# A change to a kernel

A Trainium2 kernel in raw Bass. Each change is traced through the code before it is run; then its result is given, and at the end why.

## The inputs

The reference program's inputs, by name, type and shape:

~~~text
L0_attn_x: float32 [2, 512, 512]
L0_attn_Wq: float32 [512, 512]
L0_attn_Wk: float32 [512, 128]
L0_attn_Wv: float32 [512, 128]
L0_attn_Wo: float32 [512, 512]
L0_ffn_w1q: float32 [1376, 128]
L0_ffn_a1: float32 [2, 512]
L0_ffn_b1: float32 [1376, 2]
L0_ffn_w3q: float32 [1376, 128]
L0_ffn_a3: float32 [2, 512]
L0_ffn_b3: float32 [1376, 2]
L0_ffn_w2q: float32 [512, 344]
L0_ffn_a2: float32 [2, 1376]
L0_ffn_b2: float32 [512, 2]
L1_attn_wq: float32 [512, 4096]
L1_attn_wk: float32 [512, 1024]
L1_attn_wv: float32 [512, 1024]
L1_attn_wo: float32 [4096, 512]
L1_ffn_w_gate_up: float32 [2752, 512]
L1_ffn_w_down: float32 [512, 1376]
~~~

## The kernel

This version passes the check below. Parts that the changes do not touch are left out, as marked.

~~~python
from contextlib import ExitStack
import concourse.bass as bass
from concourse import mybir
F32 = mybir.dt.float32
F32R = mybir.dt.float32r
BF16 = mybir.dt.bfloat16
ALU = mybir.AluOpType
ACT = mybir.ActivationFunctionType
AX_X = mybir.AxisListType.X
P = 128
B, T, D = 2, 512, 512
KT = D // P
NT = B * T // P
QT = T // P
NG, HPG = 8, 4
# ... lines 16 to 25 left out
class LayerNorm:
    RING = 3
    INVERSES = 5
    def __init__(self, nc, m, ctx, name, banks, folded=False, fresh=False, stats=False, first=0, count=NT, ring=RING,
                 row=None, turns=None, wrap=NT, to=None, parted=None):
        sb = lambda n, shape: ctx.enter_context(nc.sbuf_tensor(f"{name}_{n}", shape, F32))
        sem = lambda n: m.once(nc.alloc_semaphore(f"{name}_{n}"))
        self.nc, self.m, self.folded, self.fresh = nc, m, folded, fresh
        self.first, self.count, self.ring, self.wrap = first, count, ring, wrap
        self.parted = parted or [range(first, first + count)]
# ... lines 36 to 40 left out
        self.bank = turns or banks[0:ring]
# ... lines 42 to 60 left out
    def variances(self, dve, part=0):
# ... lines 62 to 74 left out
    def inverses(self, dve, part=0):
# ... lines 76 to 86 left out
        at = (self.first + t) % self.wrap
# ... lines 88 to 96 left out
    def rows(self, dve, t):
# ... lines 98 to 120 left out
    def roots(self, act, part=0):
# ... lines 122 to 168 left out
    at, w = FF_TILES[s % len(FF_TILES)]
# ... lines 170 to 178 left out
def masked_maximum(nc, m, bank, n, to):
    scores = bank[:, 0:n]
    return nc.vector.tensor_tensor_reduce(scores, scores, m.mask_w[:, T - n:T], -1.0, LARGE, ALU.add, ALU.min, to)
def attention1(nc, m, inp, fresh, ahead):
    NS = 3
    S_BANKS = [1, 2, 4, 4]
    S_CUM = [0, 1, 3, 7]
    S_ALL = 11
# ... lines 187 to 192 left out
    LAST = 2 * NG - 1
    with ExitStack() as ctx:
        sb = lambda n, shape, dt=F32: ctx.enter_context(nc.sbuf_tensor(f"a1_{n}", shape, dt))
        ps = lambda n: ctx.enter_context(nc.psum_tensor(f"a1_{n}", [P, 512], F32))
        sem = lambda n: ctx.enter_context(nc.semaphore(f"a1_{n}"))
        next_w = [x.rearrange("p (r n) -> p r n", r=NRAW) for x in m.w_split]
        w_hi, w_lo = (x.rearrange("p (c k n) -> p c k n", c=NC, k=KT) for x in m.w_split)
        wo_hi, wo_lo = sb("wo_hi", [P, HPG, D], F32R), sb("wo_lo", [P, HPG, D], F32R)
# ... lines 201 to 206 left out
        c_hi, c_lo = sb("c_hi", [P, 2, 512], F32R), sb("c_lo", [P, 2, 512], F32R)
        nmax, rsum, rinv = sb("nmax", [P, 2, HPG]), sb("rsum", [P, 2, HPG]), sb("rinv", [P, 2, HPG])
# ... lines 209 to 216 left out
        scored, turned, pt_used, x_made, v_turned, outed = (sem(n) for n in (
            "scored", "turned", "pt_used", "x_made", "v_turned", "outed"))
        maxed, inverted, normed, ring_read, c_ready, rotated, v_ready, added = (
# ... lines 220 to 270 left out
        def _(pe):
# ... lines 272 to 303 left out
            def scores(u, i, bank):
                b, n, per, e = u % 2, (i + 1) * P, HPG // S_BANKS[i], S_ALL * u + S_CUM[i] + bank
# ... lines 306 to 451 left out
        def _(dve):
            def maxima(u, i, bank):
                per, n, e = HPG // S_BANKS[i], (i + 1) * P, S_ALL * u + S_CUM[i] + bank
                dve.wait_ge(scored, e + 1)
# ... lines 456 to 461 left out
            def normalise(u, i, pair):
                dve.wait_ge(exped, 16 * u + 4 * i + 2 * (pair + 1))
                heads = slice(2 * pair, 2 * pair + 2)
                nc.vector.reciprocal(rinv[:, i % 2, heads], rsum[:, i % 2, heads]).then_inc(inverted, 1)
# ... lines 466 to 475 left out
            def head_low(u, i):
                dve.wait_ge(c_hi_done, QT * u + i + 1)
                nc.vector.tensor_tensor(c_lo[:, i % 2, :], cbank[:, :], c_hi[:, i % 2, :].bitcast(F32),
                                        ALU.subtract).then_inc(c_ready, 1)
# ... lines 480 to 602 left out
        def _(act):
            def exponentials(u, i, heads):
                per = HPG // S_BANKS[i]
# ... lines 606 to 623 left out
            def head_high(u, i):
# ... lines 625 to 628 left out
                nc.scalar.activation(c_hi[:, i % 2, :], cbank[:, :], ACT.Copy).then_inc(c_hi_done, 1)
# ... lines 630 to 652 left out
            def out_weights_high(g, h):
# ... lines 654 to 657 left out
                nc.scalar.activation(wo_hi[:, h, :], m.raw[:, slot, :], ACT.Copy).then_inc(wo_hi_done, 1)
# ... lines 659 to 766 left out
        def _(pool):
# ... lines 768 to 780 left out
            def out_weights_low(g, h):
                pool.wait_ge(wo_hi_done, HPG * g + h + 1)
                nc.gpsimd.tensor_tensor(wo_lo[:, h, :], m.raw[:, piece(g, NC + h)[0], :],
                                        wo_hi[:, h, :].bitcast(F32), ALU.subtract).then_inc(wo_ready, 1)
# ... lines 785 to 836 left out
def rotate_part(nc, m, t, row, rot_a, rot_b):
    half, heads = HD0 // 2, row.shape[1] // HD0
# ... lines 839 to 849 left out
    at = NG * HPG * HD0
    return nc.gpsimd.tensor_tensor(m.k2[t][:, :, 2, :], rotated[:, at:at + NG * HD0].rearrange("p (g n) -> p g n", n=HD0),
                                   m.k2[t][:, :, 0, :].bitcast(F32), ALU.subtract)
def project0(nc, m, inp, fresh):
    NQ, NKV = NG * HPG, NG
# ... lines 855 to 857 left out
    PARTS = [range(t, t + 2) for t in range(0, NT, 2)]
    w_v = inp["L0_qkv"].rearrange("(k p) n -> p k n", p=P)
    wo_v = inp["L0_attn_Wo"].rearrange("(k p) n -> p k n", p=P)
    with ExitStack() as ctx:
        sb = lambda n, shape, dt=F32: ctx.enter_context(nc.sbuf_tensor(f"p0_{n}", shape, dt))
        ps = lambda n: ctx.enter_context(nc.psum_tensor(f"p0_{n}", [P, 512], F32))
        sem = lambda n: m.once(nc.alloc_semaphore(f"p0_{n}"))
# ... lines 865 to 873 left out
        ln = LayerNorm(nc, m, ctx, "n0", [ps(f"turned{k}") for k in range(LayerNorm.RING)], fresh=fresh, wrap=H0_TILES, to=(m.h0_hi, m.h0_lo),
                       parted=PARTS, row=ln_rows.rearrange("p (r d) -> p r d", d=D))
        loaded, tables = [sem(f"loaded{k}") for k in range(KT)], sem("tables")
        w_hi_done, w_ready, v_read, v_ready, made, q_rotated, k_rotated, summed, hi_done, q_ready, k_ready = (sem(n) for n in (
            "w_hi_done", "w_ready", "v_read", "v_ready", "made", "q_rotated", "k_rotated", "summed", "hi_done", "q_ready", "k_ready"))
        cast, wo_loaded, wo_hi_done, idle_set = sem("cast"), sem("wo_loaded"), sem("wo_hi_done"), sem("idle_set")
        block = ctx.enter_context(nc.Block())
        @block.sync
        def _(sp):
            def load_x(first, count):
                sp.dma_start(m.x[:, first:first + count, :], m.x_in[:, first:first + count, :]).then_inc(m.x_loaded[first], 16)
# ... lines 885 to 888 left out
            sp.dma_start(m.ident[:, :], inp["c_ident"]).then_inc(m.fetched, 16)
# ... lines 890 to 895 left out
            for to, of in ((m.cos0, "c_cos0"), (m.sin0, "c_sin0"), (m.nsin0, "c_nsin0")):
                sp.dma_start(to[:, :, :], inp[of]).then_inc(tables, 16)
            sp.dma_start(m.mask[:, :], inp["c_mask"]).then_inc(m.masks, 16)
            sp.dma_start(m.mask_t[:, :], inp["c_mask_t"]).then_inc(m.masks, 16)
# ... lines 900 to 954 left out
        def _(act):
# ... lines 956 to 965 left out
            def out_weights_high(k):
                act.wait_ge(wo_loaded, 16)
                nc.scalar.activation(m.wo_hi[:, k, :], raw_wo[:, k, :], ACT.Copy).then_inc(wo_hi_done, 1)
# ... lines 969 to 993 left out
        def _(dve):
# ... lines 995 to 1028 left out
            for t in range(NT):
# ... lines 1030 to 1052 left out
                if t == NT - 2:
                    dve.wait_ge(m.masks, 16 * 2)
                    for to, of in ((m.ident_r, m.ident), (m.ident_b, m.ident), (m.mask_b, m.mask), (m.mask_t_b, m.mask_t)):
                        nc.vector.tensor_copy(to[:, :], of[:, :]).then_inc(cast, 1)
        @block.gpsimd
        def _(pool):
# ... lines 1059 to 1061 left out
            for t in range(QT):
                fill(t)
                nc.gpsimd.memset(m.q2[t][:, :, 3, :].bitcast(F32), 0.0)
# ... lines 1065 to 1070 left out
            for t in range(LATE):
# ... lines 1072 to 1078 left out
                if 2 <= t < 2 + KT:
                    k = t - 2
                    pool.wait_ge(wo_hi_done, k + 1)
                    nc.gpsimd.tensor_tensor(m.wo_lo[:, k, :], raw_wo[:, k, :], m.wo_hi[:, k, :].bitcast(F32), ALU.subtract)
def attend0(nc, m, inp):
    NU = B * NG // 2
    PAIRS = NG // 2
    X2 = 2
# ... lines 1087 to 1093 stand in the diff
    LATE_LOW = 1
    VX = X2 * VW
    def weight_at(u, i, x, j):
        return M_ALL * u + i * (i + 1) + X2 * j + x
    def live(u):
        return 0 <= u < NU
    done = m.hand_over()
    with ExitStack() as ctx:
        sb = lambda n, shape, dt=F32: ctx.enter_context(nc.sbuf_tensor(f"a0_{n}", shape, dt))
        ps = lambda n: ctx.enter_context(nc.psum_tensor(f"a0_{n}", [P, 512], F32))
# ... lines 1104 to 1117 stand in the diff
        zeroed = sem("zeroed")
        late_summed, late_hi_done, late_ready = (sem(n) for n in ("late_summed", "late_hi_done", "late_ready"))
        a_cleared, a_hi_done = sem("a_cleared"), sem("a_hi_done")
        next_ln = LayerNorm(nc, m, ctx, "n1a", None, count=QT, ring=1, turns=[None])
        b_raw = head[:, 0:QT, :, :].rearrange("p t h n -> p (t h n)")
        m.a_loaded, m.b_loaded, m.b_hi_done, m.b_ready = (nc.alloc_semaphore(f"f0_{n}") for n in (
            "a_loaded", "b_loaded", "b_hi_done", "b_ready"))
        m.w_loaded = [nc.alloc_semaphore(f"f0_w_loaded{n}") for n in range(2)]
        m.w_hi_done, m.w_ready = nc.alloc_semaphore("f0_w_hi_done"), nc.alloc_semaphore("f0_w_ready")
        m.f_made, m.f_hi_done, m.f_ready, m.a_ready = (nc.alloc_semaphore(f"f0_{n}") for n in (
            "f_made", "f_hi_done", "f_ready", "a_ready"))
        stats_made = sem("stats_made")
# ... lines 1130 to 1137 stand in the diff
        block = ctx.enter_context(nc.Block())
        @block.sync
# ... lines 1140 to 1151 stand in the diff
            emptied = []
            scored_by.clear()
            turned_at.clear()
            def claim_qkbank(reader, value):
                if emptied:
                    pe.wait_ge(*emptied.pop())
                emptied.append((reader, value))
            def claim_score():
                count["score"] += 1
                if count["score"] > NS:
                    pe.wait_ge(score_read, count["score"] - NS)
                return score[(count["score"] - 1) % NS]
            def turn_keys(u):
                if not live(u):
                    return
                bank = qkbank if u else hbank
                if u:
                    claim_qkbank(keys_read, 2 * (u + 1))
                if u == PAIRS:
                    pe.wait_ge(late_ready, 2)
                b, p = u // PAIRS, u % PAIRS
                for r in range(QT):
# ... lines 1174 to 1193 stand in the diff
                per, n = HPG // S_BANKS[i], (i + 1) * P
                out = claim_score()
                if u == 0 and x == 0 and bank == 0:
                    keep_busy(nc, m.ident_b, out, 4 if i == 0 else 3)
                if x == 0 and bank == 0:
                    pe.wait_ge(q_read, QT * u + i + 1)
                    if i == 0:
                        pe.wait_ge(keys_read, 2 * (u + 1))
                        if u == 0:
                            pe.wait_ge(zeroed, 2)
                        if u == 1:
# ... lines 1205 to 1218 stand in the diff
            def turned_scores(u, i, x, j):
                if not live(u):
# ... lines 1221 to 1231 stand in the diff
                                            start=False, stop=True)
                last.then_inc(t_scored, 1)
            def weigh(u, i, x, j):
                if not live(u):
                    return
                mm, first, last = weight_at(u, i, x, j), x == 0 and j == 0, x == 1 and j == i
                pe.wait_ge(p_ready, mm + 1)
                if first and QT * u + i >= 1:
                    pe.wait_ge(c_read, QT * u + i)
                v = m.vw[:, (u // PAIRS) * QT + j, u % PAIRS, :, x:x + 2, :].rearrange("p s c n -> p s (c n)")
                nc.tensor.matmul(cbank[0:VX, :], v[:, 0, :], p_hi[:, mm % NP, :], start=first, stop=False)
                nc.tensor.matmul(cbank[0:VX, :], v[:, 1, :], p_lo[:, mm % NP, :], start=False,
                                 stop=last).then_inc(weighed, 1)
            def turn_back(u, i):
                if not live(u):
                    return
                n = QT * u + i
                pe.wait_ge(c_read, n + 1)
                if n >= 1:
                    pe.wait_ge(head_ready, n)
                for h in range(HPG):
                    last = nc.tensor.transpose(hbank[:, h * VX:(h + 1) * VX], head_t[0:VX, n % 2, h * P:(h + 1) * P],
                                               m.ident[0:VX, 0:VX])
                last.then_inc(backed, 1)
            def turn_tile(t):
                pe.wait_ge(head_ready, QT * (PAIRS * (t // QT + 1) - 1) + t % QT + 1)
                claim_qkbank(c_ready, t + 1)
                for k in range(KT):
                    heads = slice(k * P // HD0, (k + 1) * P // HD0)
                    last = nc.tensor.transpose(qkbank[:, k * P:(k + 1) * P],
                                               head[:, t, heads, :].rearrange("p h n -> p (h n)"), m.ident[:, :])
                last.then_inc(c_turned, 1)
            def project_tile(t):
                out = claim_score()
                if t == QT:
# ... lines 1267 to 1275 stand in the diff
                pe.wait_ge(next_ln.row_ready, t + 1)
                out = claim_score()
                for k in range(KT):
                    last = nc.tensor.transpose(out[:, k * P:(k + 1) * P], next_ln.row[:, 0, k * P:(k + 1) * P], m.ident[:, :])
                last.then_inc(scored, 1)
                turned_at[t] = (out, count["score"])
            turn_keys(0)
# ... lines 1283 to 1289 stand in the diff
                if u:
                    turn_keys(u)
                turn_back(u - 1, 1)
                weigh(u - 1, 2, 0, 0)
                weigh(u - 1, 2, 1, 0)
# ... lines 1295 to 1311 stand in the diff
                    turn_rows(2)
                    turn_tile(QT + 1)
# ... lines 1314 to 1320 stand in the diff
                weigh(u - 1, 3, 0, 0)
                scores(u, 2, 0, 0)
                scores(u, 2, 0, 1)
                if first is not None:
                    turn_tile(first)
                scores(u, 2, 0, 2)
                weigh(u - 1, 3, 1, 0)
                weigh(u - 1, 3, 0, 1)
# ... lines 1329 to 1335 stand in the diff
                    project_tile(QT + 1)
                    turn_rows(3)
# ... lines 1338 to 1344 stand in the diff
                    turn_tile(first + 1)
                if tail:
                    turn_tile(QT + 2)
                weigh(u - 1, 3, 0, 2)
                turned_scores(u, 0, 1, 0)
                scores(u, 3, 0, 0)
                scores(u, 3, 0, 1)
# ... lines 1352 to 1362 stand in the diff
                turned_scores(u, 1, 0, 1)
                turned_scores(u, 1, 1, 1)
# ... lines 1365 to 1368 left out
                turned_scores(u, 2, 0, 0)
                scores(u, 3, 1, 1)
                weigh(u, 0, 1, 0)
# ... lines 1372 to 1378 stand in the diff
                turned_scores(u, 2, 0, 1)
                turn_back(u, 0)
                weigh(u, 1, 1, 0)
                weigh(u, 1, 0, 1)
                if u == NU - 1:
                    turn_rows(1)
                turned_scores(u, 2, 1, 1)
            turn_tile(QT + 3)
            pe.wait_ge(score_read, turned_at[QT - 1][1])
# ... lines 1388 to 1390 left out
        def _(dve):
            count = {"score": 0}
            def next_score():
                count["score"] += 1
                dve.wait_ge(scored, count["score"])
                return score[(count["score"] - 1) % NS]
            def maxima(u, i, x, bank):
                if not live(u):
# ... lines 1399 to 1413 stand in the diff
                    return
                dve.wait_ge(keys_turned, u + 1)
                if u >= 2:
                    dve.wait_ge(t_scored, M_ALL * (u - 1))
# ... lines 1418 to 1432 stand in the diff
                n = QT * u + i
                dve.wait_ge(weighed, weight_at(u, i, 1, i) + 1)
                if n >= 2:
                    dve.wait_ge(backed, n - 1)
                nc.vector.tensor_copy(head_t[0:VX, n % 2, :], cbank[0:VX, :]).then_inc(c_read, 1)
            def take_heads(u, i):
                if not live(u):
                    return
                n, t, at = QT * u + i, (u // PAIRS) * QT + i, X2 * HPG * (u % PAIRS)
                view = hbank[:, 0:HPG * VX].rearrange("p (h x n) -> p h x n", h=HPG, x=X2)
                s, r = head_sum[:, :, :, :], view[:, :, :, HD0]
                dve.wait_ge(backed, n + 1)
                nc.vector.reciprocal(r, r).then_inc(divided, 1)
                nc.vector.tensor_copy(s, view[:, :, :, V1:VW]).then_inc(divided, 1)
                dve.wait_ge(divided, 3 * n + 2)
                nc.vector.tensor_tensor(s, view[:, :, :, 0:HD0], s, ALU.add).then_inc(divided, 1)
                dve.wait_ge(divided, 3 * n + 3)
                if u == PAIRS and i == 0:
                    dve.wait_ge(late_ready, 2)
                to = head[:, t, at:at + X2 * HPG, :].rearrange("p (x h) n -> p h x n", x=X2)
# ... lines 1453 to 1460 stand in the diff
                nc.vector.bn_stats(m.stats[:, t, :], m.x[:, t, :]).then_inc(stats_made, 1)
            def make_row(t):
                if t:
                    dve.wait_ge(scored, turned_at[t - 1][1])
                nc.vector.tensor_scalar(next_ln.row[:, 0, :], m.x[:, t, :], next_ln.mv[:, t, 0:1], next_ln.rstd[:, t:t + 1],
                                        ALU.subtract, ALU.mult).then_inc(next_ln.row_ready, 1)
            def low_row(t):
                dve.wait_ge(next_ln.hi_done, t + 1)
                tok = next_ln.tokens(t)
                nc.vector.tensor_tensor(m.h_lo[:, :, tok], next_score()[:, :].rearrange("p (k n) -> p k n", k=KT),
                                        m.h_hi[:, :, tok].bitcast(F32), ALU.subtract).then_inc(score_read, 1)
            def low_rank_low():
                dve.wait_ge(m.b_hi_done, 1)
                at = m.b_st[64:96, :]
                nc.vector.tensor_tensor(at, b_raw[64:96, :], at.bitcast(F32), ALU.subtract).then_inc(m.b_ready, 1)
            nc.vector.memset(k_rows[0:64, 0, 1, :].bitcast(F32), 0.0).then_inc(zeroed, 1)
# ... lines 1477 to 1483 left out
            for u in range(-1, NU + 1):
                first = 2 * (u - PAIRS - 1) if u in (PAIRS + 1, PAIRS + 2) else None
                tail = u == NU
                maxima(u, 1, 0, 1)
                if u == PAIRS + 2:
# ... lines 1489 to 1491 left out
                if u == PAIRS:
                    dve.wait_ge(keys_turned, PAIRS)
# ... lines 1494 to 1497 left out
                if first is not None:
                    low(first)
                if tail:
# ... lines 1501 to 1507 stand in the diff
                    make_row(3)
                    low(QT + 1)
# ... lines 1510 to 1514 left out
                if u == NU - 1:
# ... lines 1516 to 1519 left out
                if first is not None:
                    add_tile(first)
                maxima(u, 3, 0, 0)
                maxima(u, 3, 0, 1)
                if u == NU - 1:
                    next_ln.inverses(dve)
                    make_row(0)
# ... lines 1527 to 1535 stand in the diff
                maxima(u, 3, 1, 0)
                take_heads(u - 1, 3)
# ... lines 1538 to 1546 left out
                maxima(u, 3, 1, 2)
                maxima(u, 3, 1, 3)
# ... lines 1549 to 1555 stand in the diff
                read_keys(u + 1)
                take_heads(u, 1)
                if u == NU - 1:
                    low_row(1)
                    make_row(2)
                maxima(u + 1, 0, 0, 0)
# ... lines 1562 to 1568 stand in the diff
                if not live(u):
# ... lines 1570 to 1578 stand in the diff
                    return
                mm = weight_at(u, i, x, j)
                act.wait_ge(t_scored, mm + 1)
                if mm >= NE:
                    act.wait_ge(p_ready, mm - NE + 1)
                nc.scalar.activation(prob[:, mm % NE, :], turned[mm % 2][:, :], ACT.Exp).then_inc(exped, 1)
            def high(u, i, x, j):
                if not live(u):
                    return
                mm = weight_at(u, i, x, j)
                act.wait_ge(exped, mm + 1)
                if mm >= NP:
                    act.wait_ge(weighed, mm - NP + 1)
                nc.scalar.activation(p_hi[:, mm % NP, :], prob[:, mm % NE, :], ACT.Copy).then_inc(p_hi_done, 1)
            def high_row(t):
                out, value = turned_at[t]
                act.wait_ge(scored, value)
# ... lines 1596 to 1598 left out
            def gate_up_high(n):
                act.wait_ge(m.w_loaded[n], 16)
                nc.scalar.activation(gate_up_part(m.w_both[:, 0, :, :], n), gate_up_raw(m, n), ACT.Copy).then_inc(m.w_hi_done, 1)
            def low_rank_high():
                act.wait_ge(m.b_loaded, 16 * 4)
                nc.scalar.activation(m.b_st[:, :], b_raw, ACT.Copy).then_inc(m.b_hi_done, 1)
            def late_high():
                act.wait_ge(late_summed, 1)
                r = m.late_a
                nc.scalar.activation(m.q2[NT - 1][:, :, 0:4:2, :], twice(r[:, 0:QW]), ACT.Copy,
                                     scale=float(HD0) ** -0.5).then_inc(late_hi_done, 1)
# ... lines 1610 to 1618 stand in the diff
                act.wait_ge(m.a_loaded, 32)
                nc.scalar.activation(all_groups(m.a_st[:, :, :], 2 * R), repeated(m.a_raw[:, :, :]), ACT.Copy).then_inc(a_hi_done, 1)
            for u in range(-1, NU + 1):
                first = 2 * (u - PAIRS - 1) if u in (PAIRS + 1, PAIRS + 2) else None
                ahead = 2 * (u - PAIRS) if u in (PAIRS, PAIRS + 1) else None
                last, tail = u == NU - 1, u == NU
                high(u - 1, 3, 1, 3)
                exponentials(u, 0, 0, 0)
                read_queries(u, 3)
# ... lines 1628 to 1634 left out
                if first is not None:
                    tile_high(first + 1)
                high(u, 0, 0, 0)
                if u == PAIRS + 1:
                    low_rank_down_high()
                if u == NU - 1:
# ... lines 1641 to 1679 left out
                read_queries(u + 1, 2)
# ... lines 1681 to 1695 left out
                    gate_up_high(1)
# ... lines 1697 to 1734 stand in the diff
                nc.gpsimd.tensor_tensor(p_lo[:, mm % NP, :], prob[:, mm % NE, :], p_hi[:, mm % NP, :].bitcast(F32),
                                        ALU.subtract).then_inc(p_ready, 1)
                if mm == LATE_LOW:
# ... lines 1738 to 1747 left out
def load_gate_up_part(sp, m, inp, n, loaded):
    src = inp["L0_w13_t"].rearrange("p (s n) -> p s n", s=2)
    sp.dma_start(gate_up_raw(m, n), gate_up_part(src, n)).then_inc(loaded, 16)
# ... lines 1751 to 1769 left out
def feed_forward0(nc, m, inp, ahead):
    NR = FQP // P
    LOW = slice(32, 64)
    tiles = [FQP * c + r * P for r in range(NR) for c in range(4)]
    NM = len(tiles)
    NPR, NPS = 3, 2
    PARTS, EARLY = 2 * NR, 2
    done = m.hand_over()
    with ExitStack() as ctx:
        sb = lambda n, shape, dt=F32: ctx.enter_context(nc.sbuf_tensor(f"f0_{n}", shape, dt))
        ps = lambda n: ctx.enter_context(nc.psum_tensor(f"f0_{n}", [P, 512], F32))
        sem = lambda n: m.once(nc.alloc_semaphore(f"f0_{n}"))
# ... lines 1782 to 1800 left out
        cleared, loaded_a2, loaded_d = (sem(n) for n in ("cleared", "loaded_a2", "loaded_d"))
        w_loaded = m.w_loaded + [sem(f"w_loaded{n}") for n in range(EARLY, PARTS)]
        a2_hi_done, a2_ready, d_hi_done, d_ready = (sem(n) for n in ("a2_hi_done", "a2_ready", "d_hi_done", "d_ready"))
        f_made, f_hi_done, f_ready, a_ready = m.f_made, m.f_hi_done, m.f_ready, m.a_ready
        t_made, t_hi_done, t_read, gated, upped, silued, prodded = (sem(n) for n in (
            "t_made", "t_hi_done", "t_read", "gated", "upped", "silued", "prodded"))
        p_hi_done, p_ready, summed, z_hi_done, z_ready, s_made, s_hi_done, s_read, downed, added, stats_made = (sem(n) for n in (
# ... lines 1808 to 1812 left out
        def _(sp):
            for n in range(EARLY, PARTS):
                load_gate_up_part(sp, m, inp, n, w_loaded[n])
            sp.dma_start(a2_raw[:, :, :], inp["L0_a2"]).then_inc(loaded_a2, 16)
            sp.dma_start(d_raw[:, :, :], inp["L0_w2_t"].rearrange("(r p) n -> p r n", p=P)).then_inc(loaded_d, 16)
# ... lines 1818 to 1822 left out
        def _(act):
            def weights_high(n):
                act.wait_ge(w_loaded[n], 16)
# ... lines 1826 to 2371 left out
def feed_forward1(nc, m, inp, x_out):
    tiles = FF_TILES
    NM = len(tiles)
    ALL = B * NM
    PLAIN = 3
    LAST = NM - 1
# ... lines 2378 to 2382 left out
    TOP, LOW = slice(0, 2), slice(2, 4)
# ... lines 2384 to 2401 left out
    with ExitStack() as ctx:
        sb = lambda n, shape, dt=F32: ctx.enter_context(nc.sbuf_tensor(f"f1_{n}", shape, dt))
        ps = lambda n: ctx.enter_context(nc.psum_tensor(f"f1_{n}", [P, 512], F32))
        sem = lambda n: ctx.enter_context(nc.semaphore(f"f1_{n}"))
# ... lines 2406 to 2416 left out
        bank = [ps(f"bank{k}") for k in range(4)]
        bank14, bank25, bank63, bank7 = bank
        ln = LayerNorm(nc, m, ctx, "n3", out, stats=True, first=QT, count=NT - QT, ring=QT, turns=out)
        gated, upped, silued, prodded, z_hi_done, z_ready, downed = (sem(n) for n in (
            "gated", "upped", "silued", "prodded", "z_hi_done", "z_ready", "downed"))
        formed, kept_done, folded, combined, s_hi_done, s_ready = (sem(n) for n in (
            "formed", "kept_done", "folded", "combined", "s_hi_done", "s_ready"))
        first_whole, mixed, t_hi_done, t0_ready, t1_ready = (sem(n) for n in (
            "first_whole", "mixed", "t_hi_done", "t0_ready", "t1_ready"))
        w_hi_done, w_ready = m.f1_w_hi_done, m.f1_w_ready
        finished, added = sem("finished"), sem("added")
# ... lines 2428 to 2471 left out
        def _(pe):
# ... lines 2473 to 2476 left out
            def up(n, b, p):
                e, w = hidden(n, b), tiles[n][1]
                to = bank[2 * (e % 2) + p]
# ... lines 2480 to 2482 left out
                hi, lo = piece(w_hi, (n, p)), piece(w_lo, (n, p))
# ... lines 2484 to 2526 left out
            def down(n):
                b, w = n // NM, width(downs[n])
                first, last_one = n % NM == 0, n % NM == LAST
                pe.wait_ge(z_ready, n + 1)
                pe.wait_ge(w_ready, place[downs[n]])
                hi, lo = piece(w_hi, downs[n]), piece(w_lo, downs[n])
# ... lines 2533 to 2563 left out
        def _(act):
            def weights_high(v, p):
# ... lines 2566 to 2571 left out
                hi, x = piece(w_hi, (v, p)), piece(raw, (v, p))
                if fast(v) and q == 1:
                    hi, x = hi[:, LOW, :], x[:, LOW, :]
# ... lines 2575 to 2646 left out
        def _(dve):
# ... lines 2648 to 2692 left out
            def multiply(n, b):
# ... lines 2694 to 2705 left out
                to = later[0:w, n, :] if b else prod[0:w, n % 2, :]
# ... lines 2707 to 2745 left out
        def _(pool):
            def weights_low(v, p):
                pool.wait_ge(w_hi_done, place[v, p])
                lo, x, hi = (piece(y, (v, p)) for y in (w_lo, raw, w_hi))
                if fast(v) and p == 1:
                    lo, x, hi = lo[:, LOW, :], x[:, LOW, :], hi[:, LOW, :]
# ... lines 2752 to 2800 left out
def program(nc, inp, out, phases=("attn0", "ffn0", "attn1", "ffn1")):
    with ExitStack() as ctx:
        sb = lambda n, shape, dt=F32: ctx.enter_context(nc.sbuf_tensor(n, shape, dt))
        sem = lambda n: ctx.enter_context(nc.semaphore(n))
        m = Memory()
        m.x = sb("x", [P, NT, D])
        m.ident, m.mask_w = sb("ident", [P, P]), sb("mask_w", [P, T])
# ... lines 2808 to 2830 left out
        def stage(name):
            scope = ExitStack()
            return scope, lambda n, shape, dt=F32: scope.enter_context(nc.sbuf_tensor(n, shape, dt)), name == phases[0]
# ... lines 2834 to 2841 left out
        if "attn0" in phases:
            scope, ssb, fresh = stage("attn0")
            with scope:
# ... lines 2845 to 2849 left out
                rows = (NG * HPG + NG) * HD0
                m.rot_b = [late[:, k * rows:(k + 1) * rows] for k in range(2)]
                m.late_a, m.late_b = late[:, 2 * rows:3 * rows], m.rot_b[(NT - 1) % 2]
                m.wo_hi = ssb("wo_hi", [P, KT, D], F32R)
                with nc.sbuf_tensor("raw_wo", [P, KT, D], F32) as m.raw_wo:
                    pass
                m.wo_lo = ssb("wo_lo", [P, KT, D], F32R)
# ... lines 2857 to 2921 left out
def constants():
    import numpy as np
    ident = np.eye(P, dtype=np.float32)
# ... lines 2925 to 2965 left out
~~~

## The check

Each version is built for the chip and then run in the instruction-level simulator with its race detector on. The run must end, and the outputs must be finite and agree with the reference within bounds. A version can fail by a data race, a semaphore race, a deadlock, NaN or inf, wrong values, a read of memory that it has not written, or a refusal by the build. The simulator fills memory that was never written with NaN and refuses most reads of bytes that still belong to an earlier tile.

## Change 1, to the kernel above

~~~diff
--- before.py
+++ after.py
@@ -1087,7 +1087,7 @@
     S_BANKS = [1, 2, 4, 4]
     M_ALL = X2 * J_ALL
     NS = 3
-    NE, NP, NQ = 3, 4, 2
+    NE, NP, NQ = 3, 4, 4
     V1 = HD0 + 1
     VW = HD0 + V1
     QW, KW = NG * HPG * HD0, NG * HD0
@@ -1104,14 +1104,14 @@
         sem = lambda n: m.once(nc.alloc_semaphore(f"a0_{n}"))
         wo_hi, wo_lo = m.wo_hi, m.wo_lo
         k_rows = sb("k_rows", [P, 2, X2, T], F32R)
-        q_rows, q_max = sb("q_rows", [P, HPG, P], F32R), sb("q_max", [P, NQ, HPG, P], F32R)
-        nmax = sb("nmax", [P, 2, HPG, X2])
+        q_rows = sb("q_rows", [P, NQ, HPG, P], F32R)
+        nmax, mx = sb("nmax", [P, 2, X2, HPG]), sb("mx", [P, 2, 2, P], F32R)
         prob = sb("prob", [P, NE, 512])
         p_hi, p_lo = sb("p_hi", [P, NP, 512], F32R), sb("p_lo", [P, NP, 512], F32R)
         head_t = m.raw[:, 4:6, :]
         head_sum = sb("head_sum", [P, HPG, X2, HD0])
         head = m.head
-        c_hi, c_lo = sb("c_hi", [P, 2, KT, P], F32R), sb("c_lo", [P, 2, KT, P], F32R)
+        c_hi, c_lo = sb("c_hi", [P, KT, P], F32R), sb("c_lo", [P, KT, P], F32R)
         score = [ps(f"score{k}") for k in range(NS)]
         turned = [ps("turned0"), ps("turned1")]
         qkbank, hbank, cbank = ps("qkbank"), ps("hbank"), ps("cbank")
@@ -1130,8 +1130,10 @@
         scored_by, turned_at = {}, {}
         keys_turned, q_turned, qm_turned, scored, t_scored, weighed, backed, c_turned, projected = (sem(n) for n in (
             "keys_turned", "q_turned", "qm_turned", "scored", "t_scored", "weighed", "backed", "c_turned", "projected"))
-        keys_read, qm_read, score_read, parted, c_read, divided, head_ready, c_ready = (sem(n) for n in (
-            "keys_read", "qm_read", "score_read", "parted", "c_read", "divided", "head_ready", "c_ready"))
+        keys_read, mx_hi, mx_read, score_read, c_read, divided, head_ready, c_ready = (sem(n) for n in (
+            "keys_read", "mx_hi", "mx_read", "score_read", "c_read", "divided", "head_ready", "c_ready"))
+        max_put = sem("max_put")
+        MAX_PUT = 16 * 2 * HPG
         q_read, exped, p_hi_done, p_ready, c_hi_done = (sem(n) for n in (
             "q_read", "exped", "p_hi_done", "p_ready", "c_hi_done"))
         nc.clear_and_free_semaphores(done)
@@ -1140,12 +1142,20 @@
         def _(sp):
             sp.dma_start(m.a_raw[:, :, :], inp["L0_a13"]).then_inc(m.a_loaded, 16)
             sp.dma_start(m.pick[:, :], inp["c_pick"]).then_inc(m.a_loaded, 16)
-            sp.wait_ge(c_turned, QT)
-            for g in range(4):
-                sp.dma_start(b_raw[32 * g:32 * (g + 1), :], inp["L0_b13e"]).then_inc(m.b_loaded, 16)
-            sp.wait_ge(qm_turned, QT * NU)
-            for n in range(2):
-                load_gate_up_part(sp, m, inp, n, m.w_loaded[n])
+            for n in range(QT * NU):
+                if n == QT * (PAIRS + 3):
+                    sp.wait_ge(c_turned, QT)
+                    for g in range(4):
+                        sp.dma_start(b_raw[32 * g:32 * (g + 1), :], inp["L0_b13e"]).then_inc(m.b_loaded, 16)
+                if n == QT * NU - 1:
+                    sp.wait_ge(q_turned, QT * NU)
+                    for part in range(2):
+                        load_gate_up_part(sp, m, inp, part, m.w_loaded[part])
+                sp.wait_ge(mx_read, n + 1)
+                for h in range(HPG):
+                    for e in range(2):
+                        sp.dma_start(q_rows[48 + e:P:64, n % NQ, h, :].bitcast(F32),
+                                     mx[h:X2 * HPG:HPG, n % 2, e, :].bitcast(F32)).then_inc(max_put, 16)
         @block.tensor
         def _(pe):
             count = {"score": 0}
@@ -1174,20 +1184,24 @@
                     x = m.k2[b * QT + r][:, X2 * p:X2 * (p + 1), :, :].bitcast(F32)
                     last = nc.tensor.transpose(bank[:, r * P:(r + 1) * P], x.rearrange("p g s n -> p (g s n)"), m.ident[:, :])
                 last.then_inc(keys_turned, 1)
-            def turn_queries(u, i, again):
+            def turn_queries(u, i):
                 if not live(u):
                     return
                 b, p, n = u // PAIRS, u % PAIRS, QT * u + i
-                if again:
-                    pe.wait_ge(parted, 2 * (n + 1))
-                    claim_qkbank(qm_read, n + 1)
-                else:
-                    claim_qkbank(q_read, n + 1)
+                claim_qkbank(q_read, n + 1)
                 for r in range(HPG):
                     at = X2 * (HPG * p + r)
                     x = m.q2[b * QT + i][:, at:at + X2, :, :].bitcast(F32)
                     last = nc.tensor.transpose(qkbank[:, r * P:(r + 1) * P], x.rearrange("p x s n -> p (x s n)"), m.ident[:, :])
-                last.then_inc(qm_turned if again else q_turned, 1)
+                last.then_inc(q_turned, 1)
+            def turn_maxima(u, i):
+                if not live(u):
+                    return
+                n = QT * u + i
+                pe.wait_ge(score_read, scored_by[n])
+                claim_qkbank(mx_read, n + 1)
+                nc.tensor.transpose(qkbank[0:X2 * HPG, 0:P], nmax[:, i % 2, :, :].rearrange("p x h -> p (x h)"),
+                                    m.ident[:, :]).then_inc(qm_turned, 1)
             def scores(u, i, x, bank):
                 if not live(u):
                     return
@@ -1205,14 +1219,14 @@
                             pe.wait_ge(zeroed, 5)
                 scored_by[QT * u + i] = count["score"]
                 if per == 1:
-                    nc.tensor.matmul(out[:, 0:n], q_rows[:, bank, :], k_rows[:, u % 2, x, 0:n], start=True,
+                    nc.tensor.matmul(out[:, 0:n], q_rows[:, (QT * u + i) % NQ, bank, :], k_rows[:, u % 2, x, 0:n], start=True,
                                      stop=True).then_inc(scored, 1)
                     return
                 heads = per // X2
                 first = (x * S_BANKS[i] + bank) * heads
                 for h in range(heads):
                     to = out[:, X2 * h * n:X2 * (h + 1) * n].rearrange("p (x n) -> p x n", x=X2)
-                    nc.tensor.matmul(to, q_rows[:, first + h, :], k_rows[:, u % 2, 0:X2, 0:n], start=(h == 0), stop=False)
+                    nc.tensor.matmul(to, q_rows[:, (QT * u + i) % NQ, first + h, :], k_rows[:, u % 2, 0:X2, 0:n], start=(h == 0), stop=False)
                 diagonal = out[:, 0:per * n].rearrange("p (h n) -> p h n", h=per)[:, :, i * P:n]
                 nc.tensor.matmul(diagonal, m.ident_b[:, :], m.mask_b[:, :].unsqueeze(1).to_broadcast([P, per, P]),
                                  start=False, stop=True).then_inc(scored, 1)
@@ -1221,11 +1235,11 @@
                     return
                 mm = weight_at(u, i, x, j)
                 if x == 0 and j == 0:
-                    pe.wait_ge(qm_read, QT * u + i + 1)
+                    pe.wait_ge(max_put, MAX_PUT * (QT * u + i + 1))
                 if mm >= 2:
                     pe.wait_ge(exped, mm - 1)
                 out = turned[mm % 2][:, :].rearrange("p (h n) -> p h n", h=HPG)
-                last = nc.tensor.matmul(out, k_rows[:, u % 2, x, j * P:(j + 1) * P], q_max[:, (QT * u + i) % NQ, :, :],
+                last = nc.tensor.matmul(out, k_rows[:, u % 2, x, j * P:(j + 1) * P], q_rows[:, (QT * u + i) % NQ, :, :],
                                         start=True, stop=(j < i))
                 if j == i:
                     last = nc.tensor.matmul(out, m.ident_b[:, :], m.mask_t_b[:, :].unsqueeze(1).to_broadcast([P, HPG, P]),
@@ -1267,9 +1281,9 @@
                     keep_busy(nc, m.ident_b, out, 6)
                 pe.wait_ge(c_ready, t + 1)
                 for k in range(KT):
-                    nc.tensor.matmul(out[:, :], c_hi[:, t % 2, k, :], wo_hi[:, k, :], start=(k == 0), stop=False)
-                    high = nc.tensor.matmul(out[:, :], c_hi[:, t % 2, k, :], wo_lo[:, k, :], start=False, stop=False)
-                    last = nc.tensor.matmul(out[:, :], c_lo[:, t % 2, k, :], wo_hi[:, k, :], start=False, stop=(k == KT - 1))
+                    nc.tensor.matmul(out[:, :], c_hi[:, k, :], wo_hi[:, k, :], start=(k == 0), stop=False)
+                    high = nc.tensor.matmul(out[:, :], c_hi[:, k, :], wo_lo[:, k, :], start=False, stop=False)
+                    last = nc.tensor.matmul(out[:, :], c_lo[:, k, :], wo_hi[:, k, :], start=False, stop=(k == KT - 1))
                 high.then_inc(projected, 1)
                 last.then_inc(scored, 1)
             def turn_rows(t):
@@ -1283,7 +1297,7 @@
             for u in range(-1, NU + 1):
                 first = 2 * (u - PAIRS - 1) if u in (PAIRS + 1, PAIRS + 2) else None
                 tail = u == NU
-                turn_queries(u - 1, 3, 1)
+                turn_maxima(u - 1, 3)
                 weigh(u - 1, 1, 1, 1)
                 turned_scores(u - 1, 2, 0, 2)
                 turned_scores(u - 1, 2, 1, 2)
@@ -1295,17 +1309,17 @@
                 weigh(u - 1, 2, 0, 1)
                 if tail:
                     turn_tile(QT)
-                turned_scores(u - 1, 3, 0, 0)
-                turn_queries(u, 1, 0)
+                turn_queries(u, 1)
                 scores(u, 0, 0, 0)
                 scores(u, 0, 1, 0)
+                turned_scores(u - 1, 3, 0, 0)
                 turned_scores(u - 1, 3, 1, 0)
                 weigh(u - 1, 2, 1, 1)
                 weigh(u - 1, 2, 0, 2)
                 scores(u, 1, 0, 0)
                 turned_scores(u - 1, 3, 0, 1)
                 weigh(u - 1, 2, 1, 2)
-                turn_queries(u, 0, 1)
+                turn_maxima(u, 0)
                 turned_scores(u - 1, 3, 1, 1)
                 if tail:
                     project_tile(QT)
@@ -1314,7 +1328,7 @@
                 scores(u, 1, 0, 1)
                 scores(u, 1, 1, 0)
                 scores(u, 1, 1, 1)
-                turn_queries(u, 2, 0)
+                turn_queries(u, 2)
                 turn_back(u - 1, 2)
                 turned_scores(u - 1, 3, 0, 2)
                 turned_scores(u - 1, 3, 1, 2)
@@ -1329,7 +1343,7 @@
                 scores(u, 2, 0, 3)
                 turned_scores(u - 1, 3, 0, 3)
                 turned_scores(u - 1, 3, 1, 3)
-                turn_queries(u, 1, 1)
+                turn_maxima(u, 1)
                 weigh(u - 1, 3, 1, 1)
                 scores(u, 2, 1, 0)
                 if tail:
@@ -1338,7 +1352,7 @@
                 scores(u, 2, 1, 1)
                 scores(u, 2, 1, 2)
                 turned_scores(u, 0, 0, 0)
-                turn_queries(u, 3, 0)
+                turn_queries(u, 3)
                 scores(u, 2, 1, 3)
                 if first is not None:
                     project_tile(first)
@@ -1352,11 +1366,11 @@
                 turned_scores(u, 1, 0, 0)
                 weigh(u - 1, 3, 1, 2)
                 scores(u, 3, 0, 2)
+                turn_maxima(u, 2)
                 scores(u, 3, 0, 3)
                 weigh(u - 1, 3, 0, 3)
                 weigh(u - 1, 3, 1, 3)
                 turned_scores(u, 1, 1, 0)
-                turn_queries(u, 2, 1)
                 if u == NU - 1:
                     turn_rows(0)
                 scores(u, 3, 1, 0)
@@ -1372,7 +1386,7 @@
                 scores(u, 3, 1, 2)
                 turned_scores(u, 2, 1, 0)
                 scores(u, 3, 1, 3)
-                turn_queries(u + 1, 0, 0)
+                turn_queries(u + 1, 0)
                 if first is not None:
                     project_tile(first + 1)
                 weigh(u, 1, 0, 0)
@@ -1399,15 +1413,16 @@
                     return
                 per, n = HPG // S_BANKS[i], (i + 1) * P
                 if x == 0 and bank == 0 and QT * u + i >= 2:
-                    dve.wait_ge(parted, 2 * (QT * u + i - 1))
+                    dve.wait_ge(qm_turned, QT * u + i - 1)
                 if per == 1:
                     if u == 0 and i == 2:
                         dve.wait_ge(zeroed, 3)
-                    masked_maximum(nc, m, next_score(), n, nmax[:, i % 2, bank, x:x + 1]).then_inc(score_read, 1)
+                    masked_maximum(nc, m, next_score(), n, nmax[:, i % 2, x, bank:bank + 1]).then_inc(score_read, 1)
                     return
-                at = (x * S_BANKS[i] + bank) * per
-                nc.vector.tensor_reduce(nmax[:, i % 2, :, :].rearrange("p h x -> p (h x)")[:, at:at + per],
-                                        next_score()[:, 0:per * n].rearrange("p (h n) -> p h n", h=per),
+                heads = per // X2
+                first = (x * S_BANKS[i] + bank) * heads
+                nc.vector.tensor_reduce(nmax[:, i % 2, :, first:first + heads].rearrange("p x h -> p h x"),
+                                        next_score()[:, 0:per * n].rearrange("p (h x n) -> p h x n", h=heads, x=X2),
                                         AX_X, ALU.max, negate=True).then_inc(score_read, 1)
             def read_keys(u):
                 if not live(u):
@@ -1418,15 +1433,19 @@
                 bank = qkbank if u else hbank
                 nc.vector.tensor_copy(k_rows[0:64, u % 2, 0, :], bank[0:64, :]).then_inc(keys_read, 1)
                 nc.vector.tensor_copy(k_rows[64:P, u % 2, 1, :], bank[64:P, :]).then_inc(keys_read, 1)
-            def read_queries(u, i):
+            def split_maxima(u, i):
                 if not live(u):
                     return
                 n = QT * u + i
+                rows = X2 * HPG
                 dve.wait_ge(qm_turned, n + 1)
-                if n >= NQ:
-                    s = n - NQ
-                    dve.wait_ge(t_scored, weight_at(s // QT, s % QT, 1, s % QT) + 1)
-                nc.vector.tensor_copy(q_max[:, n % NQ, :, :], qkbank[:, :].rearrange("p (h n) -> p h n", h=HPG)).then_inc(qm_read, 1)
+                if n >= 2:
+                    dve.wait_ge(max_put, MAX_PUT * (n - 1))
+                hi = mx[0:rows, n % 2, 0, :]
+                nc.vector.tensor_copy(hi, qkbank[0:rows, 0:P]).then_inc(mx_hi, 1)
+                dve.wait_ge(mx_hi, n + 1)
+                nc.vector.tensor_tensor(mx[0:rows, n % 2, 1, :], qkbank[0:rows, 0:P], hi.bitcast(F32),
+                                        ALU.subtract).then_inc(mx_read, 1)
             def read_heads(u, i):
                 if not live(u):
                     return
@@ -1453,8 +1472,8 @@
                 nc.vector.tensor_tensor(to, s, r.unsqueeze(3).to_broadcast([P, HPG, X2, HD0]), ALU.mult).then_inc(head_ready, 1)
             def low(t):
                 dve.wait_ge(c_hi_done, t + 1)
-                nc.vector.tensor_tensor(c_lo[:, t % 2, :, :], qkbank[:, :].rearrange("p (k n) -> p k n", k=KT),
-                                        c_hi[:, t % 2, :, :].bitcast(F32), ALU.subtract).then_inc(c_ready, 1)
+                nc.vector.tensor_tensor(c_lo[:, :, :], qkbank[:, :].rearrange("p (k n) -> p k n", k=KT),
+                                        c_hi[:, :, :].bitcast(F32), ALU.subtract).then_inc(c_ready, 1)
             def add_tile(t):
                 nc.vector.tensor_tensor(m.x[:, t, :], next_score()[:, :], m.x[:, t, :], ALU.add).then_inc(score_read, 1)
                 dve.wait_ge(score_read, count["score"])
@@ -1501,7 +1520,7 @@
                     low(QT)
                 take_heads(u - 1, 2)
                 maxima(u, 2, 0, 3)
-                read_queries(u, 1)
+                split_maxima(u, 1)
                 if tail:
                     add_tile(QT)
                     low_row(2)
@@ -1527,9 +1546,9 @@
                 if first is not None:
                     low(first + 1)
                 maxima(u, 3, 0, 2)
+                split_maxima(u, 2)
                 maxima(u, 3, 0, 3)
                 read_heads(u - 1, 3)
-                read_queries(u, 2)
                 if u == NU - 1:
                     low_row(0)
                     make_row(1)
@@ -1549,7 +1568,7 @@
                 if first is not None:
                     add_tile(first + 1)
                 take_heads(u, 0)
-                read_queries(u, 3)
+                split_maxima(u, 3)
                 read_heads(u, 1)
                 if u == 0:
                     late_low()
@@ -1562,7 +1581,7 @@
                 maxima(u + 1, 0, 1, 0)
                 maxima(u + 1, 1, 0, 0)
                 read_heads(u, 2)
-                read_queries(u + 1, 0)
+                split_maxima(u + 1, 0)
         @block.scalar
         def _(act):
             def read_queries(u, i):
@@ -1570,9 +1589,10 @@
                     return
                 n = QT * u + i
                 act.wait_ge(q_turned, n + 1)
-                if n >= 1:
-                    act.wait_ge(scored, scored_by[n - 1])
-                nc.scalar.activation(q_rows[:, :, :], qkbank[:, :].rearrange("p (h n) -> p h n", h=HPG),
+                if n >= NQ:
+                    s = n - NQ
+                    act.wait_ge(t_scored, weight_at(s // QT, s % QT, 1, s % QT) + 1)
+                nc.scalar.activation(q_rows[:, n % NQ, :, :], qkbank[:, :].rearrange("p (h n) -> p h n", h=HPG),
                                      ACT.Copy).then_inc(q_read, 1)
             def exponentials(u, i, x, j):
                 if not live(u):
@@ -1610,9 +1630,9 @@
                 nc.scalar.activation(m.k2[NT - 1][:, :, 0:2, :], twice(r[:, QW:QW + KW]), ACT.Copy).then_inc(late_hi_done, 1)
             def tile_high(t):
                 act.wait_ge(c_turned, t + 1)
-                if t >= 2:
-                    act.wait_ge(projected, t - 1)
-                nc.scalar.activation(c_hi[:, t % 2, :, :], qkbank[:, :].rearrange("p (k n) -> p k n", k=KT),
+                if t >= 1:
+                    act.wait_ge(projected, t)
+                nc.scalar.activation(c_hi[:, :, :], qkbank[:, :].rearrange("p (k n) -> p k n", k=KT),
                                      ACT.Copy).then_inc(c_hi_done, 1)
             def low_rank_down_high():
                 act.wait_ge(a_cleared, 1)
@@ -1697,38 +1717,17 @@
                 exponentials(u, 3, 1, 3)
         @block.gpsimd
         def _(pool):
-            def put_maxima(u, i):
-                if not live(u):
-                    return
-                n, t, at = QT * u + i, (u // PAIRS) * QT + i, X2 * HPG * (u % PAIRS)
-                heads = m.q2[t][:, at:at + X2 * HPG, 3, :]
-                both = nmax[:, i % 2, :, :].rearrange("p h x -> p (h x)")
-                pool.wait_ge(score_read, scored_by[n])
-                nc.gpsimd.tensor_copy(heads[:, :, 0], both).then_inc(parted, 1)
-                pool.wait_ge(parted, 2 * n + 1)
-                nc.gpsimd.tensor_tensor(heads[:, :, 1], both, heads[:, :, 0].bitcast(F32), ALU.subtract).then_inc(parted, 1)
             nc.gpsimd.memset(k_rows[64:P, 0, 0, :].bitcast(F32), 0.0).then_inc(zeroed, 1)
             pool.wait_ge(zeroed, 2)
             nc.gpsimd.memset(m.mask_w[:, 0:T - P], 0.0).then_inc(zeroed, 1)
             nc.gpsimd.tensor_tensor(m.late_a, m.late_a, m.late_b, ALU.add).then_inc(late_summed, 1)
-            put_maxima(0, 0)
-            put_maxima(0, 1)
             pool.wait_ge(zeroed, 3)
-            pool.wait_ge(parted, 4)
+            pool.wait_ge(late_summed, 1)
             nc.gpsimd.memset(k_rows[64:P, 1, 0, :].bitcast(F32), 0.0).then_inc(zeroed, 1)
             pool.wait_ge(zeroed, 4)
             nc.gpsimd.memset(k_rows[0:64, 1, 1, :].bitcast(F32), 0.0).then_inc(zeroed, 1)
             pool.wait_ge(zeroed, 5)
             for mm in range(M_ALL * NU):
-                u, k = mm // M_ALL, mm % M_ALL
-                if k == 0:
-                    put_maxima(u, 2)
-                if k == 6:
-                    put_maxima(u, 3)
-                if k == 12:
-                    put_maxima(u + 1, 0)
-                if k == 16:
-                    put_maxima(u + 1, 1)
                 pool.wait_ge(p_hi_done, mm + 1)
                 if mm >= NP:
                     pool.wait_ge(weighed, mm - NP + 1)
~~~

### Trace

1. Hunks in order.
- Constants: NQ goes from 2 to 4.
- SBUF: q_rows becomes a ring of 4, q_max goes, nmax is [P, 2, X2, HPG], mx [P, 2, 2, P] is new, and c_hi/c_lo lose their pair.
- Semaphores: mx_hi, mx_read and max_put are added; qm_read and parted go; MAX_PUT = 16·2·4 = 128.
- SP: 32 trips, each with 8 DMAs from mx into q_rows rows 48+e and 112+e, all on max_put. The b13e and gate/up loads sit at n == 28 and n == 31.
- PE: turn_maxima replaces the second query transpose (qkbank[0:8, 0:128]); scores and turned_scores index the ring; turned_scores waits on max_put; some calls move.
- DVE: maxima write the new nmax layout, split_maxima replaces read_queries, and low uses one c_lo.
- ACT: read_queries waits on t_scored; tile_high waits `projected, t`.
- Pool: put_maxima and its waits go.

2. Space. q_rows plus q_max held 2 + 4 KiB per partition. Now q_rows holds 8 KiB and mx 2 KiB, while c_hi and c_lo give back 2 KiB each. The net change is nil, and nmax keeps its size.

3. Layout. Does the maximum reach the right row? A transposed query row is (x s n), so with 128 rows for 2·4·16, slot s = 3 starts at 48 for x = 0 and 112 for x = 1. `q_rows[48 + e:P:64, ...]` names exactly those two rows. The source `mx[h:X2 * HPG:HPG, ...]` is partitions h and h+4, which are (x, h) after `"p x h -> p (x h)"`. With per > 1 the bank order is (h x n), and the reduce writes `"p x h -> p h x"`; with per == 1 the write is nmax[.., x, bank]. Both agree.

4. Legality. The transpose takes [P, 8] fp32 with ident into one bank. split_maxima reads PSUM once per instruction, with SBUF as the other input; all start at partition 0. The DMA touches SBUF only, and its partition step is in dim 0. These operands close.

5. Could a score matmul see the maxima in rows 48/49? The DMA of tile n follows `sp.wait_ge(mx_read, n + 1)`, which follows qm_turned, which follows `pe.wait_ge(score_read, scored_by[n])`. Every turn_maxima call stands after all scores of its tile: (u,0) after scores(u,0,1,0), (u,1) after scores(u,1,1,1), (u,2) after scores(u,2,1,3), and (u,3) in the next trip. So the scores have finished before the put.

6. Ring reuse of q_rows. Tile 4 reuses slot 0. read_queries waits `t_scored, weight_at(0, 0, 1, 0) + 1`, and PE issues that turned score before turn_queries(1, 0). A cycle is ruled out there, and the last reader is covered.

7. nmax reuse: tile 2 waits `qm_turned, 1`, so tile 0 has been transposed. PE issues turn_maxima(0, 0) ahead of scores(0, 2, 0, 0), so DVE can proceed.

8. c_hi with one buffer: tile_high(1) waits `projected, 1`, and project_tile(first) stands before turn_tile(first + 1). `projected` is on `high`, ahead of the last matmul that reads c_lo. Does low(t+1) overwrite c_lo too early? add_tile(first) stands between low(first) and low(first + 1) on DVE, and its next_score waits for `scored` of that last matmul. In the tail, add_tile(QT) precedes low(QT + 1). This closes for the printed calls.

9. qkbank claims. turn_maxima(u, 2) now waits for q_read of (u, 3), which ACT gives after exponentials(u, 0, 0, 0); PE has issued that turned score earlier. DVE's split_maxima(u, 2) stands before maxima(u, 3, 0, 3), matching PE. In the moved call, scores(u, 0, 0, 0) wait on q_read of (u, 0) before turned_scores(u - 1, 3, 0, 0); ACT's place for that read is left out.

10. Removed Pool waits: `parted` 4 ordered the late fills; `late_summed, 1` takes its place. Whether later Pool lines use the removed names u and k is left out.

11. SP side loads: n == 28 waits c_turned 4, produced in trips u = 5 and 6. n == 31 waits q_turned 32, the last transpose of q2, and PE transposes of k2 came before it in order. What else gate_up_raw covers is left out.

12. Now max_put itself. Each DMA does `.then_inc(max_put, 16)`, eight per tile, every tile on the same semaphore. PE waits `max_put, MAX_PUT * (QT * u + i + 1)`: 128 for tile 0, 256 for tile 1. Is tile 0 alone able to supply the first 128?

SP never waits on max_put. Between tile 0's batch and tile 1's batch it waits only `mx_read, 2`. That is DVE's split_maxima(0, 1), whose wait `if n >= 2` does not apply at n = 1. It needs qm_turned 2, hence turn_maxima(0, 1) on PE.

13. Does PE hold turn_maxima(0, 1) behind the max_put wait? PE order in trip 0: turn_maxima(0, 0), the rest of scores(0, 1, ..) after scores(0, 1, 0, 0), turn_queries(0, 2), scores(0, 2, 0, ..), turn_maxima(0, 1), scores(0, 2, 1, 0..2), then turned_scores(0, 0, 0, 0) with `wait max_put 128`. The transpose of tile 1 comes first. Its own waits are score_read and the claim on q_read of tile 2, neither of which follows max_put. So tile 1's DMAs may be issued while tile 0's are still in flight.

14. Does the queue order them? The Trainium skill's DMA page says completion is not FIFO per issuing engine, and that with two DMAs in flight on one semaphore a wait for the earlier count can pass on the later DMA's early engine increments. Each DMA here adds through several engine increments, so 128 can be reached as part of tile 0 plus part of tile 1. Then turned_scores(0, 0, 0, 0) could read q_rows rows 48/49 before their last put has landed.

15. Middle and last trips. For n = 4u the same order holds, since turn_maxima(u, 1) precedes turned_scores(u, 0, 0, 0). At u = 7, the wait for 128·29 can be met with increments of tile 29. DVE's own guard `dve.wait_ge(max_put, MAX_PUT * (n - 1))` at n = 2 asks for 128 while tile 1's increments may be arriving, so it has the same ambiguity. Only the final 4096 is a full total.

16. Is there another ordering between the batches? The mx slots alternate (n % 2), so tile 1 needs nothing from tile 0's puts; its guard begins at n = 2 and reaches back two tiles. q_rows slots 0 and 1 differ, so no reader ties them either. Nothing printed orders tile 0's completions before tile 1's increments.

17. Weighing. Data layout, legality, ring reuse and the printed claim order hold. The one fault is structural and present at the first turned score: a threshold on max_put that different DMA increments can meet. It does not depend on a particular timing to be detectable as unordered increments. The memory race on q_rows is its consequence and comes second. A hang from the unseen ACT order or a name left over in Pool is possible but rests on unseen lines. The forecast is a semaphore race on max_put.

Verdict before the run: it fails with a semaphore race (chance of passing: 12 in 100).

### Result

The version failed with a semaphore race.

~~~text
SemaphoreRace: PE (I-1172) waits for semaphore $186 a0_max_put >= 128, which can be met by SP (I-804) (incremented it to 16), SP (I-805) (incremented it to 32), SP (I-806) (incremented it to 48), SP (I-807) (incremented it to 64), SP (I-808) (incremented it to 80), SP (I-809) (incremented it to 96), SP (I-810) (incremented it to 112), SP (I-811) (incremented it to 128) and also by SP (I-807) (incremented it to 64), SP (I-808) (incremented it to 80), SP (I-809) (incremented it to 96), SP (I-810) (incremented it to 112), SP (I-811) (incremented it to 128), SP (I-813) (incremented it to 144), SP (I-814) (incremented it to 160), SP (I-815) (incremented it to 176): on hardware the wait may pass after either.
~~~

## Trying a fix

Steps 12 to 16 found this: the 128 that PE (I-1172) awaits on a0_max_put is met by SP I-804 to I-811, or by I-807 to I-811 with I-813 to I-815. One semaphore per `mx` slot makes DVE's existing two-tile guard supply the missing order.

~~~diff
--- before.py
+++ after.py
@@ -1133,5 +1133,5 @@
         keys_read, mx_hi, mx_read, score_read, c_read, divided, head_ready, c_ready = (sem(n) for n in (
             "keys_read", "mx_hi", "mx_read", "score_read", "c_read", "divided", "head_ready", "c_ready"))
-        max_put = sem("max_put")
+        max_put = [sem(f"max_put{k}") for k in range(2)]
         MAX_PUT = 16 * 2 * HPG
         q_read, exped, p_hi_done, p_ready, c_hi_done = (sem(n) for n in (
@@ -1156,5 +1156,5 @@
                     for e in range(2):
                         sp.dma_start(q_rows[48 + e:P:64, n % NQ, h, :].bitcast(F32),
-                                     mx[h:X2 * HPG:HPG, n % 2, e, :].bitcast(F32)).then_inc(max_put, 16)
+                                     mx[h:X2 * HPG:HPG, n % 2, e, :].bitcast(F32)).then_inc(max_put[n % 2], 16)
         @block.tensor
         def _(pe):
@@ -1236,5 +1236,5 @@
                 mm = weight_at(u, i, x, j)
                 if x == 0 and j == 0:
-                    pe.wait_ge(max_put, MAX_PUT * (QT * u + i + 1))
+                    pe.wait_ge(max_put[(QT * u + i) % 2], MAX_PUT * ((QT * u + i) // 2 + 1))
                 if mm >= 2:
                     pe.wait_ge(exped, mm - 1)
@@ -1441,5 +1441,5 @@
                 dve.wait_ge(qm_turned, n + 1)
                 if n >= 2:
-                    dve.wait_ge(max_put, MAX_PUT * (n - 1))
+                    dve.wait_ge(max_put[n % 2], MAX_PUT * (n // 2))
                 hi = mx[0:rows, n % 2, 0, :]
                 nc.vector.tensor_copy(hi, qkbank[0:rows, 0:P]).then_inc(mx_hi, 1)
~~~

Tile n + 2 increments the same semaphore only after `mx_read`, which follows DVE's wait for all of tile n's puts, so its increments come after every one that PE's wait counts. DVE asks 128 at n = 2 and n = 3, and each semaphore ends at 2048. One more semaphore is used. The remaining risks are faults hidden by the first: ACT's unseen order, the single `c_lo` in the tail, and left-out Pool lines. A pass is likelier than not. Chance of passing: 77 in 100.

The patched version passed the check.

The pass confirms that the split by parity removes the ambiguous totals and that the pairing holds; the patched version was not run on a chip. The patch cures the fault. It adds no wait, so the puts of neighbouring tiles may still overlap, and the whole change stays at the price of one more semaphore. The risks that the forecast left on unprinted lines did not show in the check. No other printed place needs mending.

## Why change 1 failed

A wait on a count is sound when each increment that it does not count is ordered after the wait, or after the increments that it counts. The Trainium skill's DMA page gives the reason for DMAs: completion is not FIFO, and two in flight on one semaphore let the earlier wait pass early. Before the change no DMA carried the maxima: PE waited for `qm_read`, which DVE's copies raised one tile at a time, in order. On a chip the turned score could read rows 48 and 49 (or 112 and 113) of `q_rows` before they land; harm follows from that page, though not run.

The trace in hindsight. The forecast was right, by the true cause. Steps 12 to 14 decided it, and step 16's absence of another ordering agrees with the message. Step 15 is false in two places. Its DVE guard at n = 2 is not ambiguous: the `dve.wait_ge(qm_turned, n + 1)` ahead of it needs `turn_maxima(0, 2)`, which PE issues after `turned_scores(0, 1, 0, 0)` has waited for 256, and no put of tile 2 can be issued before that. Nor is 4096 the only full total: only PE's waits for i = 0 have the next tile's `turn_maxima` ahead of them in PE's order, so the totals for i = 1, 2 and 3 are full as well. Step 9 is false for u = 5 and 6 where it names what `turn_maxima(u, 2)` claims: `turn_tile(first + 1)` claims `qkbank` after `turn_queries(u, 3)`, so there `turn_maxima(u, 2)` waits for `c_ready`. DVE's `low(first + 1)` stands before `split_maxima(u, 2)`, so this does not bear on the verdict. Steps 8 to 11 left ACT's call order, the Pool names and the extent of gate_up_raw to unprinted lines; the patched version keeps these lines, so no deadlock or build refusal came from them in the check. The layout reading of step 3 is borne out in the simulator likewise.

To carry over. When a change puts several DMA batches on one counting semaphore, check whether the next batch's increments are ordered after the wait for the previous one's total, or after the increments that this wait counts. If they are ordered after neither, and the waiter does not already know that total reached through an earlier wait (as DVE does at n = 2), that total is ambiguous: give the batches in flight separate semaphores, or add a wait that orders them.
